# A change to a kernel

A Trainium2 kernel in raw Bass for eight cores. Each change is traced through the code before it is run; then its result is given, and at the end why.

## The inputs

From the reference program:

~~~python
kernel_name = 'mk_seq_postln_d1_jaxref_1024_d92851'
def setup_inputs(seed: int = 0):
    np.random.seed(seed)
    _w = jnp.asarray
    def _L0_attn_setup():
        import jax, jax.numpy as jnp
        import numpy as np
        import math
        D_MODEL = 1024
        N_HEADS = 16
        D_K = D_MODEL // N_HEADS
        MAX_REL = 32
        key = jax.random.key(seed)
        ks = jax.random.split(key, 8)
        B, S = (8, 1024)
        x = jax.random.normal(ks[0], (B, S, D_MODEL), dtype=jnp.float32)
        scale = 1.0 / math.sqrt(D_MODEL)
        Wq = jax.random.normal(ks[1], (D_MODEL, D_MODEL), dtype=jnp.float32) * scale
        Wk = jax.random.normal(ks[2], (D_MODEL, D_MODEL), dtype=jnp.float32) * scale
        Wv = jax.random.normal(ks[3], (D_MODEL, D_MODEL), dtype=jnp.float32) * scale
        Wo = jax.random.normal(ks[4], (D_MODEL, D_MODEL), dtype=jnp.float32) * scale
        b_o = jnp.zeros((D_MODEL,), dtype=jnp.float32)
        rel_k_emb = jax.random.normal(ks[5], (2 * MAX_REL + 1, D_K), dtype=jnp.float32) * 0.02
        rel_v_emb = jax.random.normal(ks[6], (2 * MAX_REL + 1, D_K), dtype=jnp.float32) * 0.02
        return {'x': x, 'Wq': Wq, 'Wk': Wk, 'Wv': Wv, 'Wo': Wo, 'b_o': b_o, 'rel_k_emb': rel_k_emb, 'rel_v_emb': rel_v_emb}
    _L0_attn_in = _L0_attn_setup()
    def _L0_ffn_setup():
        import jax, jax.numpy as jnp
        import numpy as np
        B, S, D_MODEL, D_HIDDEN = (4, 2048, 1024, 4096)
        def act_quant(x):
            scale = 127.0 / jnp.clip(jnp.max(jnp.abs(x), axis=-1, keepdims=True), 1e-05)
            return jnp.clip(jnp.round(x * scale), -128, 127) / scale
        def weight_quant(w):
            scale = 1.0 / jnp.clip(jnp.mean(jnp.abs(w)), 1e-05)
            return jnp.clip(jnp.round(w * scale), -1, 1) / scale
        def bit_linear(x, w):
            xq = x + jax.lax.stop_gradient(act_quant(x) - x)
            wq = w + jax.lax.stop_gradient(weight_quant(w) - w)
            return jnp.einsum('bsd,hd->bsh', xq, wq)
        def depthwise_conv1d(x_bcl, w, b):
            y = jax.lax.conv_general_dilated(x_bcl, w, window_strides=(1,), padding=[(1, 1)], dimension_numbers=('NCH', 'OIH', 'NCH'), feature_group_count=x_bcl.shape[1])
            return y + b[None, :, None]
        key = jax.random.key(seed)
        ks = jax.random.split(key, 5)
        lim1 = 1.0 / np.sqrt(D_MODEL)
        lim2 = 1.0 / np.sqrt(D_HIDDEN)
        limc = 1.0 / np.sqrt(3.0)
        return {'x': jax.random.normal(ks[0], (B, S, D_MODEL), dtype=jnp.float32), 'w1': jax.random.uniform(ks[1], (D_HIDDEN, D_MODEL), jnp.float32, -lim1, lim1), 'conv_w': jax.random.uniform(ks[2], (D_HIDDEN, 1, 3), jnp.float32, -limc, limc), 'conv_b': jax.random.uniform(ks[3], (D_HIDDEN,), jnp.float32, -limc, limc), 'w2': jax.random.uniform(ks[4], (D_MODEL, D_HIDDEN), jnp.float32, -lim2, lim2)}
    _L0_ffn_in = _L0_ffn_setup()
    _d = {
        "L0_attn_x": _L0_attn_in["x"],
        "L0_attn_Wq": _L0_attn_in["Wq"],
        "L0_attn_Wk": _L0_attn_in["Wk"],
        "L0_attn_Wv": _L0_attn_in["Wv"],
        "L0_attn_Wo": _L0_attn_in["Wo"],
        "L0_attn_b_o": _L0_attn_in["b_o"],
        "L0_attn_rel_k_emb": _L0_attn_in["rel_k_emb"],
        "L0_attn_rel_v_emb": _L0_attn_in["rel_v_emb"],
        "L0_ffn_w1": _L0_ffn_in["w1"],
        "L0_ffn_conv_w": _L0_ffn_in["conv_w"],
        "L0_ffn_conv_b": _L0_ffn_in["conv_b"],
        "L0_ffn_w2": _L0_ffn_in["w2"],
    }
    _x0 = _d["L0_attn_x"]
    _d["L0_attn_x"] = jax.random.normal(jax.random.fold_in(jax.random.key(seed), 1), (8, 2048, 1024), dtype=_x0.dtype)
    del _x0
    return _d
~~~

## The kernel

This version passes the check below. Parts that the changes do not touch are left out, as marked.

~~~python
import numpy as np
import concourse.bass as bass
import concourse.mybir as mybir
from contextlib import ExitStack
from concourse.bass_utils import run_bass_kernel_spmd
F32 = mybir.dt.float32
BF16 = mybir.dt.bfloat16
FP8 = mybir.dt.float8e4
AF = mybir.ActivationFunctionType
ALU = mybir.AluOpType
AX = mybir.AxisListType.X
RND_C = 1.5 * 2 ** 23
LOW = -3.0e38
S, D, H, DH = 2048, 1024, 16, 4096
NT, KC, HC = S // 128, D // 128, DH // 128
NPAIR = 32
LAG = 20
NSTEP = 16 * NPAIR + LAG
NPT = 6
WIN = 192
CW = WIN + 96
CPAD = 8 * CW + 96
LP = 320
USLOT = 4 * 128 * (LP + 1)
FSLOT = 8 * 128 * LP
SB_BYTES = 212832
ABS_AT = 24
WS_AT = 44
class Prog:
    def __init__(self):
        self.nc = bass.Bass("TRN2", target_bir_lowering=False)
        self._dram()
        self._sbuf()
        self._psum()
        self._count()
# ... lines 36 to 56 left out
    def _sbuf(self):
        nc = self.nc
        arena = nc.alloc_sbuf_tensor("arena", [128, SB_BYTES], mybir.dt.uint8)
        base = nc.lookup_mloc(arena).addr
        top = [base]
        def at(name, cols, dtype, alias=None, rows=128):
            n = (cols * mybir.dt.size(dtype) + 31) & ~31
            off = top[0] if alias is None else alias
            if alias is None:
                top[0] += n
            return nc.alloc_sbuf_tensor_at(name, [rows, cols], dtype, offset=off)
        o_kt, o_qt, o_vh, o_vl, o_a = (base + 32768 * i for i in range(5))
        o_w = o_a + 65536
        top[0] = o_w
        self.kt = at("kt", 8 * S, BF16, o_kt)
        self.qt = at("qt", 8 * S, BF16, o_qt)
# ... lines 73 to 78 left out
        K = 1024
        self.pt = at("pt", NPT * 1024, BF16, o_a)
        self.pw = at("pw", 8 * WIN, BF16, o_a + 12 * K)
        self.ut = at("ut", 2 * 1024, BF16, o_a + 15 * K)
        self.mrow = at("mrow", 2 * 512, BF16, o_a + 19 * K)
        self.mcol = at("mcol", 512, BF16, o_a + 21 * K)
        self.rec = at("rec", 512, F32, o_a + 22 * K)
        self.fbuf = at("fbuf", 2 * 8 * WIN, BF16, o_a + 53 * K)
        self.cb = [at("cb%d" % i, CPAD, BF16, o_a + o * K) for i, o in enumerate((24, 59, 48))]
        self.mx = at("mx", 2 * 48, F32, o_a + 29 * K)
        self.m8 = at("m8", 24, F32, o_a + 29 * K + 384)
        self.onesf = at("onesf", 128, F32, o_a + 29 * K + 512)
        self.xr = [at("xr%d" % i, D, F32, o_a + o * K) for i, o in enumerate((24, 0, 4))]
        self.bob = at("bob", D, F32, o_a + 28 * K)
# ... lines 93 to 111 left out
        self.ident = at("ident", 128, BF16)
        self.identf = at("identf", 128, F32)
        self.gk = at("gk", WIN, BF16)
        self.rvd = at("rvd", 128, BF16)
        self.dmix = at("dmix", 64, BF16)
        self.sel = [at("sel%d" % i, 128, BF16) for i in range(3)]
        self.selw = at("selw", WIN, BF16)
        self.onesb = at("onesb", 64, BF16)
        self.rv64 = at("rv64", 64, F32)
        self.rv0 = at("rv0", 64, F32)
# ... lines 122 to 125 left out
        self.st = at("st", 24, F32)
        self.q2 = at("q2", 20, F32)
        assert top[0] - base <= SB_BYTES, top[0] - base
    def _psum(self):
        nc = self.nc
        self.pss = [nc.alloc_psum_tensor("pss%d" % i, [128, 1024], F32) for i in range(3)]
        self.psc = nc.alloc_psum_tensor("psc", [128, 512], F32)
        self.psm = nc.alloc_psum_tensor("psm", [128, 512], F32)
    def bank(self, i):
        if i < 6:
            return self.pss[i // 2][:, (i % 2) * 512:(i % 2) * 512 + 512]
        return self.psc[:, :] if i == 6 else self.psm[:, :]
    def _count(self):
        self.ej, n = {}, 0
# ... lines 140 to 142 left out
        for T in range(NSTEP):
            a, s = divmod(T, 16)
            b, u = divmod(T - LAG, 16)
            if 0 <= b < NPAIR:
                self.ej["S", b, u] = n
                n += 2
            if a + 1 < NPAIR and s < 4:
                self.ej["F", a + 1, s] = n
                n += 1
            if 0 <= b < NPAIR and u < 4:
                self.ej["W", b, u] = n
                n += 1
# ... lines 155 to 157 left out
            if T == WS_AT + 2:
                self.ej["ws", 0, 0] = n
                n += 1
    def rbank(self, j):
        return self.bank(j % 3)
    def ebank(self, j):
        return self.bank(3 + j % 3)
    def window(self, t):
        return (32 if t == 0 else 0), (160 if t == NT - 1 else WIN)
    def kinds(self, g, u):
        r = u - 4 * g
        if r <= -2:
            return ((1, 0, 512),)
        if r >= 3:
            return ((0, 0, 512),)
        c = 128 * (r + 1)
        return tuple(k for k in ((0, 0, c), (2, c, c + 128), (1, c + 128, 512)) if k[1] < k[2])
# ... lines 175 to 191 left out
    def dve_consts(self, e):
# ... lines 193 to 201 left out
        e.memset(self.sel[2][:, 0:96], 1.0)
        e.memset(self.sel[2][:, 96:128], 0.0)
        e.memset(self.dmix[:, :], 0.0)
        e.memset(self.selw[:, :], 0.0)
        e.memset(self.sel[0][:, :], 0.0).then_inc(s["c_set"], 1)
        e.wait_ge(s["c_set"], 2)
        for r in (0, 64):
            e.memset(self.sel[2][r:r + 2, 96:128], 1.0)
            e.memset(self.sel[0][r:r + 2, :], 1.0)
            e.memset(self.selw[r:r + 2, :], 1.0)
        e.wait_ge(s["c_in"], 16 * 5)
        e.tensor_scalar(self.gk[:, 0:128], bass.AP(self.rkt, 0, [[65, 128], [0, 128]]),
                        self.rkt[:, 64:65], None, ALU.subtract)
# ... lines 215 to 218 left out
    def gp_consts(self, e):
        s = self.sem
        e.wait_ge(s["c_set"], 2)
        e.affine_select(self.ident[:, :], self.ident[:, :], [[-1, 128]],
                        ALU.is_equal, 0.0, base=0, channel_multiplier=1)
        e.affine_select(self.identf[:, :], self.identf[:, :], [[-1, 128]],
                        ALU.is_equal, 0.0, base=0, channel_multiplier=1).then_inc(s["c_ident"], 1)
    def gp_load(self, e):
        s = self.sem
        def weight(dst, src, sem):
            for i in range(4):
                e.dma_start(out=dst[:, i * 2048:(i + 1) * 2048],
                            in_=bass.AP(src, i * 256 * D, [[D, 128], [128 * D, 2], [1, D]])
                            ).then_inc(s[sem], 16)
        def columns(nb):
            for i in range(2):
                e.dma_start(out=bass.AP(self.xt, i * 4 * S + nb * 512, [[KC * S, 128], [S, 4], [1, 512]]),
                            in_=bass.AP(self.xt_in, i * 512 * S + nb * 512, [[S, 128], [128 * S, 4], [1, 512]])
                            ).then_inc(s["x_in%d" % nb], 16)
# ... lines 238 to 274 left out
    def on_act(self, i):
        return i < ABS_AT and i % 2 == 0
    def proj_free(self, e, i):
        if self.on_act(i):
            e.wait_ge(self.sem["proj_act"], i // 2 + 1)
        else:
            e.wait_ge(self.sem["proj_dve"], sum(1 for k in range(i + 1) if not self.on_act(k)))
    def proj_dst(self, i):
        t, nb, p = (self.kt if i < 32 else self.qt), (i % 32) // 8, i % 8
        return t[:, p * S + nb * 512: p * S + nb * 512 + 512]
    def act_proj(self, e):
        s = self.sem
        for i in range(0, ABS_AT, 2):
            e.wait_ge(s["proj_ps"], i + 1)
            e.activation(self.proj_dst(i), self.bank(i % 8), AF.Copy,
                         scale=1.0 if i < 32 else 0.125).then_inc(s["proj_act"], 1)
        for i in range(64):
            e.wait_ge(s["a_in%d" % (i % 3)], 16 * (i // 3 + 1))
            w = self.wst[:, i % 3 * 1024: i % 3 * 1024 + 1024]
            e.activation(w, w, AF.Abs, accum_out=self.wsum[:, i:i + 1]).then_inc(s["w_abs"], 1)
    def sp_abs(self, e):
        s = self.sem
        e.wait_ge(s["z_out"], 16 * 5)
        e.wait_ge(s["wq_in"], 64)
        for i in range(64):
            if i >= 3:
                e.wait_ge(s["w_abs"], i - 2)
            self.load_w(e, i, s["a_in%d" % (i % 3)])
    def load_w(self, e, i, sem):
        o = self.wst[:, i % 3 * 1024: i % 3 * 1024 + 1024]
        if i < 32:
            kc, c = i // 4, i % 4 * 1024
            e.dma_start(out=o, in_=self.w1_in[kc * 128:(kc + 1) * 128, c:c + 1024]).then_inc(sem, 16)
        else:
            hc = i - 32
            e.dma_start(out=o, in_=self.w2_in[hc * 128:(hc + 1) * 128, :]).then_inc(sem, 16)
    def dve_proj(self, e):
        s = self.sem
        for i in range(64):
# ... lines 314 to 319 left out
            e.tensor_scalar(self.proj_dst(i), self.bank(i % 8), 1.0 if i < 32 else 0.125, None,
                            ALU.mult).then_inc(s["proj_dve"], 1)
        for i in range(64, 96):
            tt, hf = (i - 64) // 2, i % 2
# ... lines 324 to 330 left out
    def q0(self, pr):
        return (pr % 8) * S + (pr // 8) * 512
    def pe_rel(self, e, pr, i):
        s = self.sem
        j = self.ej["F", pr, i]
        if j >= 3:
            e.wait_ge(s["e_done"], j - 2)
        hs = slice(i // 2 * 64, i // 2 * 64 + 64)
        for k in range(2):
            q = self.q0(pr) + (i % 2 * 2 + k) * 128
            m = e.matmul(self.ebank(j)[:, k * WIN:(k + 1) * WIN], self.qt[hs, q:q + 128], self.gk[hs, :],
                         start=(k == 0), stop=(k == 1))
        m.then_inc(s["e_ps"], 1)
    def pe_first(self, e, T):
        s = self.sem
        pr, st = divmod(T, 16)
        tl, c = divmod(st, 4)
        t = (pr // 8) * 4 + tl
        w0, w1 = self.window(t)
        base = 128 * t - 32
        a, b = max(base + w0, 512 * c), min(base + w1, 512 * c + 512)
        if st == 0:
            e.wait_ge(s["c_skew%d" % (pr % 3)], 32 * (pr // 3 + 1))
        last = [None, None]
        for hp in range(2):
            j = 2 * T + hp
            if j >= 3:
                e.wait_ge(s["mx"], j - 2)
            hs = slice(hp * 64, hp * 64 + 64)
            p = (pr % 8) * S
            last[hp] = e.matmul(self.rbank(j), self.qt[hs, p + t * 128: p + t * 128 + 128],
                                self.kt[hs, p + c * 512: p + c * 512 + 512], start=True, stop=a >= b)
        if a < b:
            for hp in range(2):
                cb = 96 + (hp * 4 + tl) * CW + a - base
                last[hp] = e.matmul(self.rbank(2 * T + hp)[:, a - 512 * c: b - 512 * c], self.ident[:, :],
                                    self.cb[pr % 3][:, cb: cb + b - a], start=False, stop=True)
        for hp in range(2):
            last[hp].then_inc(s["r_ps"], 1)
    def pe_second(self, e, pr, u):
        s = self.sem
        g, p = pr // 8, (pr % 8) * S
        j = self.ej["S", pr, u]
        q = self.q0(pr)
        last = [None, None]
        for hp in range(2):
            if j + hp >= 3:
                e.wait_ge(s["e_done"], j + hp - 2)
            hs = slice(hp * 64, hp * 64 + 64)
            e.matmul(self.ebank(j + hp), self.kt[hs, p + u * 128: p + u * 128 + 128],
                     self.qt[hs, q:q + 512], start=True, stop=False)
        for tl in range(4):
            d = u - 4 * g - tl
            if abs(d) > 1:
                continue
            for hp in range(2):
                cb = (hp * 4 + tl) * CW + 128 * (d + 1)
                e.matmul(self.ebank(j + hp)[:, tl * 128:tl * 128 + 128],
                         self.cb[pr % 3][:, cb:cb + 128], self.ident[:, :], start=False, stop=False)
        if u == 0:
            e.wait_ge(s["e_done"], self.ej["M", pr, 0] + 1)
        for kind, c0, c1 in self.kinds(g, u):
            for hp in range(2):
                r = slice(hp * 64, hp * 64 + 64)
                o = pr % 2 * 512
                last[hp] = e.matmul(self.ebank(j + hp)[:, c0:c1], self.sel[kind][r, :],
                                    self.mrow[r, o + c0:o + c1], start=False, stop=(c1 == 512))
        for hp in range(2):
            last[hp].then_inc(s["e_ps"], 1)
    def pe_window(self, e, pr, i):
        s = self.sem
        hp = i // 2
        j = self.ej["W", pr, i]
        hs = slice(hp * 64, hp * 64 + 64)
        e.wait_ge(s["e_done"], j - 2)
        for k in range(2):
            tl = i % 2 * 2 + k
            t = (pr // 8) * 4 + tl
            w0, w1 = self.window(t)
            o = self.ebank(j)[:, k * WIN + w0:k * WIN + w1]
            q, kb = self.q0(pr) + tl * 128, (pr % 8) * S + 128 * t - 32
            cb, mr = 96 + (hp * 4 + tl) * CW, pr % 2 * 512 + tl * 128
            e.matmul(o, self.qt[hs, q:q + 128], self.kt[hs, kb + w0:kb + w1], start=True, stop=False)
            e.matmul(o, self.ident[:, :], self.cb[pr % 3][:, cb + w0:cb + w1], start=False, stop=False)
            m = e.matmul(o, self.mrow[hs, mr:mr + 128], self.selw[hs, 0:w1 - w0], start=False, stop=True)
        m.then_inc(s["e_ps"], 1)
    def pe_mrow(self, e, pr):
        s = self.sem
        j = self.ej["M", pr, 0]
        e.wait_ge(s["e_done"], j - 2)
        e.wait_ge(s["m"], 7 * (pr + 1))
        for tl in range(4):
            m = e.matmul(self.ebank(j)[:, tl * 128:tl * 128 + 128], self.mcol[:, tl * 128:tl * 128 + 128],
                         self.ident[:, :], start=True, stop=True)
        m.then_inc(s["e_ps"], 1)
    def pe_av(self, e, pr, u):
        s = self.sem
        e.wait_ge(s["e_done"], self.ej["S", pr, u] + 2)
        if u == 0 and pr:
            e.wait_ge(s["nrm"], pr)
            e.wait_ge(s["ln"], 2 * pr - 1)
        vb, pb = u * D + (pr % 8) * 128, (16 * pr + u) % NPT * 1024
        for kind, c0, c1 in self.kinds(pr // 8, u):
# ... lines 434 to 440 left out
        for hp in range(2):
# ... lines 442 to 444 left out
    def pe_band(self, e, pr):
        s = self.sem
        for hp in range(2):
            e.wait_ge(s["ut%d" % hp], 32 * (pr + 1))
            for blk in range(2):
                ub = hp * 1024 + blk * 512
                m = e.matmul(self.psc[hp * 64:hp * 64 + 64, :], self.rvd[:, blk * 64:blk * 64 + 64],
                             self.ut[:, ub:ub + 512], start=False, stop=(blk == 1))
        m.then_inc(s["av"], 1)
    def pe_attention(self, e):
# ... lines 455 to 462 left out
        for T in range(NSTEP + 1):
            a, st = divmod(T, 16)
            b, u = divmod(T - LAG, 16)
            if 0 <= b < NPAIR:
                self.pe_second(e, b, u)
            if a < NPAIR:
                self.pe_first(e, T)
            if a + 1 < NPAIR and st < 4:
                self.pe_rel(e, a + 1, st)
            if 0 <= b < NPAIR and u < 4:
                self.pe_window(e, b, u)
            if 1 <= a <= NPAIR and st == 2:
                self.pe_mrow(e, a - 1)
            if T == WS_AT + 2:
                j = self.ej["ws", 0, 0]
                e.wait_ge(s["e_done"], j - 2)
                e.wait_ge(s["w_sc"], 1)
                e.matmul(self.ebank(j)[:, 0:2], self.onesf[:, :], self.sw[:, 6:8],
                         start=True, stop=True).then_inc(s["e_ps"], 1)
            if u == 0 and b >= 1:
                self.pe_av(e, b - 1, 15)
                self.pe_band(e, b - 1)
            if 0 <= b < NPAIR and u >= 2:
                if u == 2:
                    self.pe_av(e, b, 0)
                self.pe_av(e, b, u - 1)
    def act_rel(self, e, pr, i):
        s = self.sem
        j = self.ej["F", pr, i]
        e.wait_ge(s["e_ps"], j + 1)
        if pr >= 2 and i == 0:
            e.wait_ge(s["f_out"], 32 * (pr - 1))
        o = ((pr % 2) * 8 + 2 * i) * WIN
        e.activation(self.fbuf[:, o:o + 2 * WIN], self.ebank(j)[:, 0:2 * WIN], AF.Copy).then_inc(s["e_done"], 1)
    def act_exp(self, e, pr, u, hp):
        s = self.sem
        j, n = self.ej["S", pr, u] + hp, 16 * pr + u
        e.wait_ge(s["e_ps"], j + 1)
        if n >= NPT:
            e.wait_ge(s["avs"], n - NPT + 1)
        o = n % NPT * 1024 + hp * 512
        e.activation(self.pt[:, o:o + 512], self.ebank(j), AF.Exp).then_inc(s["e_done"], 1)
    def act_window(self, e, pr, i):
        s = self.sem
        j, hp = self.ej["W", pr, i], i // 2
        e.wait_ge(s["e_ps"], j + 1)
        if i % 2 == 0:
            e.wait_ge(s["u_out%d" % hp], 16 * pr)
        t = (pr // 8) * 4 + i % 2 * 2
        c0, c1 = self.window(t)[0], WIN + self.window(t + 1)[1]
        o = 2 * i * WIN
        e.activation(self.pw[:, o + c0:o + c1], self.ebank(j)[:, c0:c1], AF.Exp).then_inc(s["e_done"], 1)
    def act_mrow(self, e, pr):
        s = self.sem
        j = self.ej["M", pr, 0]
        e.wait_ge(s["e_ps"], j + 1)
        if pr >= 2:
            e.wait_ge(s["av"], pr - 1)
        o = pr % 2 * 512
        e.activation(self.mrow[:, o:o + 512], self.ebank(j), AF.Copy).then_inc(s["e_done"], 1)
    def act_ln(self, e, pr):
        s = self.sem
        e.wait_ge(s["avs"], 16 * pr + 16)
        if pr:
            e.wait_ge(s["nrm"], pr)
        e.activation(self.rec[:, :], self.psm[:, :], AF.Ln).then_inc(s["ln"], 1)
    def act_inv(self, e, pr):
        s = self.sem
        e.wait_ge(s["ln"], 2 * pr + 1)
        e.activation(self.rec[:, :], self.rec[:, :], AF.Exp, scale=-1.0).then_inc(s["ln"], 1)
    def act_attention(self, e):
        s = self.sem
# ... lines 535 to 537 left out
        for T in range(NSTEP + 2):
            a, st = divmod(T, 16)
            b, u = divmod(T - LAG, 16)
            if 0 <= b < NPAIR:
                self.act_exp(e, b, u, 0)
            if u == 1 and b >= 1:
                self.act_ln(e, b - 1)
            if 0 <= b < NPAIR:
                self.act_exp(e, b, u, 1)
            if u == 1 and b >= 1:
                self.act_inv(e, b - 1)
            if a + 1 < NPAIR and st < 4:
                self.act_rel(e, a + 1, st)
            if 0 <= b < NPAIR and u < 4:
                self.act_window(e, b, u)
            if 1 <= a <= NPAIR and st == 2:
                self.act_mrow(e, a - 1)
            if T == WS_AT + 2:
                j = self.ej["ws", 0, 0]
                e.wait_ge(s["e_ps"], j + 1)
                e.activation(self.sw[:, 8:10], self.ebank(j)[:, 0:2], AF.Copy).then_inc(s["e_done"], 1)
    def mxcol(self, pr, hp, tl, c):
        return ((pr % 2 * 2 + hp) * 4 + tl) * 6 + c
    def dve_max(self, e, T):
        s = self.sem
        pr, st = divmod(T, 16)
        tl, c = divmod(st, 4)
        g = pr // 8
        edge = 128 * (4 * g + tl) - 32
        for hp in range(2):
            j = 2 * T + hp
            b = self.rbank(j)
            o = self.mxcol(pr, hp, tl, 0)
            e.wait_ge(s["r_ps"], j + 1)
            k = min(max(edge - 512 * c, 0), 512)
            if k:
                r = e.reduce_max(self.mx[:, o + c:o + c + 1], b[:, 0:k], axis=AX)
            if k < 512:
                n = o + c + (2 if tl == 0 else 1) if k == 0 else o + g + 1
                r = e.reduce_max(self.mx[:, n:n + 1], b[:, k:512], axis=AX)
            r.then_inc(s["mx"], 1)
    def dve_rowmax(self, e, pr):
        s, g = self.sem, pr // 8
        k = 7 * pr
        far, near, m = (self.m8[:, 8 * i:8 * i + 8] for i in range(3))
        mx = self.mx[:, pr % 2 * 48:pr % 2 * 48 + 48].rearrange("p (t c) -> p t c", c=6)
        dl = bass.AP(self.cb[pr % 3], 96, [[CPAD, 128], [CW, 8]])
        def col(i):
            return bass.AP(self.mcol, i, [[512, 128], [64, 2], [128, 4]])
        e.wait_ge(s["mx"], 32 * (pr + 1))
        if pr:
            e.wait_ge(s["m"], 7 * pr)
        e.reduce_max(far, mx[:, :, 0:g + 1], axis=AX).then_inc(s["m"], 1)
        e.reduce_max(near, mx[:, :, g + 1:6], axis=AX).then_inc(s["m"], 1)
        e.wait_ge(s["m"], k + 1)
        e.tensor_add(far, far, dl).then_inc(s["m"], 1)
        if pr:
            e.wait_ge(s["e_ps"], self.ej["M", pr - 1, 0] + 1)
        e.tensor_copy(col(2), dl.rearrange("p (h t) -> p h t", t=4)).then_inc(s["m"], 1)
        e.wait_ge(s["m"], k + 3)
        e.tensor_max(m, far, near).then_inc(s["m"], 1)
        e.wait_ge(s["m"], k + 5)
        e.tensor_scalar(col(0), m.rearrange("p (h t) -> p h t", t=4), -1.0, None, ALU.mult).then_inc(s["m"], 1)
        e.wait_ge(s["m"], k + 6)
        e.scalar_tensor_tensor(col(1), m.rearrange("p (h t) -> p h t", t=4), -1.0, col(0), ALU.mult,
                               ALU.subtract).then_inc(s["m"], 1)
    def dve_normalise(self, e, pr):
        s = self.sem
        e.wait_ge(s["av"], pr + 1)
        e.wait_ge(s["ln"], 2 * pr + 2)
        q = self.q0(pr)
        e.tensor_mul(self.qt[:, q:q + 512], self.psc[:, :], self.rec[:, :]).then_inc(s["nrm"], 1)
    def dve_attention(self, e):
        s = self.sem
# ... lines 612 to 616 left out
        e.memset(self.mx[:, :], LOW)
        e.memset(self.pw[:, :], 0.0).then_inc(s["a_set"], 1)
        e.wait_ge(s["a_set"], 1)
        for T in range(NSTEP + 2):
            a, st = divmod(T, 16)
            b, u = divmod(T - LAG, 16)
            if a < NPAIR:
                if st == 0 and a in (16, 24):
                    g = a // 8
                    e.wait_ge(s["m"], 7 * a)
                    e.memset(bass.AP(self.mx, g, [[96, 128], [48, 2], [24, 2]]), LOW).then_inc(s["mlow"], 1)
                    e.wait_ge(s["mlow"], g - 1)
                if st == 0 and a >= 2:
                    e.wait_ge(s["m"], 7 * (a - 1))
                self.dve_max(e, T)
                if st == 15:
                    self.dve_rowmax(e, a)
# ... lines 634 to 646 left out
    def dve_wscale(self, e):
        s, sw = self.sem, self.sw
        e.wait_ge(s["e_done"], self.ej["ws", 0, 0] + 1)
        e.tensor_scalar(sw[:, 0:2], sw[:, 8:10], 1.0 / (D * DH), 1e-5, ALU.mult,
                        ALU.max).then_inc(s["w_sc"], 2)
        e.wait_ge(s["w_sc"], 3)
        e.reciprocal(sw[:, 2:4], sw[:, 0:2]).then_inc(s["w_sc"], 1)
        e.tensor_scalar(sw[:, 4:6], sw[:, 0:2], 1.0 / 127.0, None, ALU.mult).then_inc(s["w_sc"], 1)
    def gp_ternary(self, e):
        s = self.sem
# ... lines 657 to 660 left out
        for i in range(64):
# ... lines 662 to 665 left out
            e.wait_ge(s["w_in%d" % m], 16 * (i // 3 + 1))
            e.tensor_scalar(w, w, self.sw[:, c:c + 1], RND_C, ALU.mult, ALU.add).then_inc(s["w_tern"], 1)
            e.wait_ge(s["w_tern"], 3 * i + 1)
            e.tensor_scalar(w, w, RND_C, -1.0, ALU.subtract, ALU.max).then_inc(s["w_tern"], 1)
            e.wait_ge(s["w_tern"], 3 * i + 2)
            e.tensor_scalar(o, w, 1.0, None, ALU.min).then_inc(s["w_tern"], 1)
            e.wait_ge(s["w_tern"], 3 * i + 3)
            if i < 32:
# ... lines 674 to 681 left out
    def sp_rel_out(self, e, pr, hp):
        s = self.sem
        e.wait_ge(s["e_done"], self.ej["F", pr, 2 * hp + 1] + 1)
        if pr >= 2 and hp == 0:
            e.wait_ge(s["c_skew%d" % ((pr - 2) % 3)], 32 * ((pr - 2) // 3 + 1))
        par = pr % 2
        e.dma_start(out=bass.AP(self.f_d, par * FSLOT + hp * 4 * 128 * LP, [[LP, 128], [128 * LP, 4], [1, WIN]]),
                    in_=bass.AP(self.fbuf, (par * 8 + 4 * hp) * WIN, [[16 * WIN, 128], [WIN, 4], [1, WIN]])
                    ).then_inc(s["f_out"], 16)
    def sp_rel_back(self, e, pr):
        s, par = self.sem, pr % 2
        e.wait_ge(s["f_out"], 32 * (pr + 1))
        if pr >= 3:
            e.wait_ge(s["av"], pr - 2)
        for hp in range(2):
            e.dma_start(out=bass.AP(self.cb[pr % 3], 96 + 4 * hp * CW, [[CPAD, 128], [CW, 4], [1, WIN]]),
                        in_=bass.AP(self.f_d, par * FSLOT + hp * 4 * 128 * LP + 127,
                                    [[LP - 1, 128], [128 * LP, 4], [1, WIN]])).then_inc(s["c_skew%d" % (pr % 3)], 16)
    def sp_window(self, e, pr, hp):
        s, par = self.sem, pr % 2
        e.wait_ge(s["e_done"], self.ej["W", pr, 2 * hp + 1] + 1)
        if pr == 24 and hp == 0:
            e.wait_ge(s["a_set"], 2)
        if pr >= 2:
            e.wait_ge(s["ut%d" % hp], 32 * (pr - 1))
        e.dma_start(out=bass.AP(self.u_d, (par * 2 + hp) * USLOT + 127, [[LP, 128], [128 * (LP + 1), 4], [1, WIN]]),
                    in_=bass.AP(self.pw, hp * 4 * WIN, [[8 * WIN, 128], [WIN, 4], [1, WIN]])
                    ).then_inc(s["u_out%d" % hp], 16)
    def sp_band(self, e, pr, hp):
        s, par = self.sem, pr % 2
        e.wait_ge(s["u_out%d" % hp], 16 * (pr + 1))
        if pr:
            e.wait_ge(s["av"], pr)
        for blk in range(2):
            o = hp * 1024 + blk * 512
            e.dma_start(out=self.ut[:, o:o + 512],
                        in_=bass.AP(self.u_d, (par * 2 + hp) * USLOT + blk * 128, [[LP + 1, 512], [1, 128]]),
                        transpose=True).then_inc(s["ut%d" % hp], 16)
    def sp_attention(self, e):
        s = self.sem
        e.wait_ge(s["proj_dve"], 96 - ABS_AT // 2)
        e.wait_ge(s["a_set"], 1)
        for hp in range(2):
# ... lines 725 to 739 left out
    def gp_oproj(self, e):
        s = self.sem
        e.wait_ge(s["bo_in"], 16)
        for tt in range(NT):
            x = self.xr[tt % 3][:, :]
            e.wait_ge(s["xr_in%d" % (tt % 3)], 16 * (tt // 3 + 1))
            e.tensor_add(x, x, self.bob[:, :]).then_inc(s["xb"], 1)
    def sp_oproj(self, e):
        s = self.sem
        e.wait_ge(s["av"], NPAIR)
        e.dma_start(out=self.bob[:, :], in_=bass.AP(self.bo_in, 0, [[0, 128], [1, D]])).then_inc(s["bo_in"], 16)
        for tt in range(3):
# ... lines 752 to 756 left out
        e.dma_start(out=self.cbi[:, :], in_=self.cb_in[:, :]).then_inc(s["cwb_in"], 16)
        e.wait_ge(s["nrm"], NPAIR)
        for i in range(4):
            e.dma_start(out=self.w1q[:, i * 8192:(i + 1) * 8192],
                        in_=self.w1q_d[:, i * 8192:(i + 1) * 8192]).then_inc(s["w1q_in"], 16)
        for tt in range(NT):
# ... lines 763 to 766 left out
            e.dma_start(out=self.xqt[:, :].rearrange("p (k t) -> p k t", t=S)[:, :, tt * 128:(tt + 1) * 128],
                        in_=self.xq[:, tt % 2 * D: tt % 2 * D + D], transpose=True).then_inc(s["xqt%d" % (tt % 2)], 16)
            if tt + 3 < NT:
                e.wait_ge(s["x1_out%d" % (tt % 3)], 16 * (tt // 3 + 1))
                e.dma_start(out=self.xr[tt % 3][:, :],
                            in_=self.x_in[(tt + 3) * 128:(tt + 4) * 128, :]).then_inc(s["xr_in%d" % (tt % 3)], 16)
    def pe_oproj(self, e):
        s = self.sem
        e.wait_ge(s["wo_in"], 64)
        e.wait_ge(s["nrm"], NPAIR)
        for tt in range(NT):
            if tt >= 3:
# ... lines 779 to 786 left out
    def dve_norm1(self, e):
        s, st = self.sem, self.st
        for tt in range(NT):
# ... lines 790 to 803 left out
            e.wait_ge(s["n1"], k + 3)
            e.tensor_scalar(x, x, st[:, 12:13], st[:, 14:15], ALU.subtract, ALU.mult).then_inc(s["n1"], 1)
            e.wait_ge(s["n1"], k + 4)
            e.tensor_reduce(st[:, 15:16], x, axis=AX, op=ALU.max,
                            apply_absolute_value=True).then_inc(s["n1"], 1)
            e.wait_ge(s["n1"], k + 5)
            e.tensor_scalar(st[:, 16:17], st[:, 15:16], 1e-5, None, ALU.max).then_inc(s["n1"], 1)
# ... lines 811 to 821 left out
    def f1bank(self, f):
        return (self.pss[0][:, 0:512], self.pss[0][:, 512:1024], self.pss[1][:, 0:512])[f % 3]
    def f2bank(self, tl):
        return (self.pss[1][:, 512:1024], self.pss[2][:, 0:512], self.pss[2][:, 512:1024], self.psc[:, :])[tl]
    def sp_w2(self, e, q):
        s = self.sem
        if q >= 3:
            e.wait_ge(s["f2"], q - 2)
        c = q % 8 * 4096
        e.dma_start(out=self.w2s[:, q % 3 * 4096: q % 3 * 4096 + 4096],
                    in_=self.w2q_d[:, c:c + 4096]).then_inc(s["w2_in%d" % (q % 3)], 16)
# ... lines 833 to 855 left out
        for tl in range(4):
            e.wait_ge(s["out%d" % tl], 64)
    def pe_f1(self, e, f):
        s = self.sem
        b, hc = f // HC, f % HC
        if f >= 3:
            e.wait_ge(s["cv"], 2 * (f - 2))
        for kc in range(KC):
            m = e.matmul(self.f1bank(f), self.w1q[:, kc * DH + hc * 128: kc * DH + hc * 128 + 128],
                         self.xqt[:, kc * S + b * 512: kc * S + b * 512 + 512],
                         start=(kc == 0), stop=(kc == KC - 1))
        m.then_inc(s["f1"], 1)
# ... lines 868 to 889 left out
        for tl in range(4):
# ... lines 891 to 894 left out
        for tl in range(4):
# ... lines 896 to 919 left out
    def act_ident(self, e, f):
        s = self.sem
        b, hc = f // HC, f % HC
        e.wait_ge(s["f1"], f + 1)
        if b:
            e.wait_ge(s["q"], HC * (b - 1) + hc // 2 * 2 + 2)
        e.activation(self.h2[:, hc * 512:(hc + 1) * 512], self.f1bank(f), AF.Identity,
                     bias=self.cbi[:, hc:hc + 1], scale=self.cw[:, HC + hc:HC + hc + 1]).then_inc(s["id"], 1)
    def act_silu(self, e, b, j):
        s = self.sem
        e.wait_ge(s["hl"], 8 * b + j + 1)
        h = self.h2[:, j * 2048:(j + 1) * 2048]
        e.activation(h, h, AF.Silu).then_inc(s["si"], 1)
# ... lines 933 to 945 left out
    def act_sd2(self, e, b):
        s = self.sem
        e.wait_ge(s["n2"], 13 * b + 8)
        e.activation(self.n2s[:, 8:12], bass.AP(self.n2s, 1, [[16, 128], [2, 4]]), AF.Sqrt,
                     bias=self.epsc[:, :]).then_inc(s["sd2"], 1)
    def act_norm1(self, e):
        s = self.sem
        for tt in range(NT):
            e.wait_ge(s["n1"], 9 * tt + 2)
            e.activation(self.st[:, 20:21], self.st[:, 13:14], AF.Sqrt,
                         bias=self.epsc[:, :]).then_inc(s["sd1"], 1)
# ... lines 957 to 1017 left out
        for st in range(2):
# ... lines 1019 to 1029 left out
    def dve_out(self, e, b, hf):
        s = self.sem
        e.wait_ge(s["f2"], 8 * b + 4 * hf + 4)
        for tl in range(4):
            if hf == 0:
                e.wait_ge(s["y_in%d" % tl], 16 * (b + 1))
            y = self.y[:, tl * D + hf * 512: tl * D + hf * 512 + 512]
            e.scalar_tensor_tensor(y, self.f2bank(tl), self.a2[b % 2][:, tl:tl + 1], y, ALU.mult,
                                   ALU.add).then_inc(s["ev"], 1)
    def dve_stats2(self, e, b):
        s, st, n2 = self.sem, self.st, self.n2s
        e.wait_ge(s["ev"], 8 * b + 8)
        for tl in range(4):
            y = self.y[:, tl * D:(tl + 1) * D]
            if tl:
                e.wait_ge(s["n2"], 13 * b + 2 * tl)
            e.bn_stats(st[:, 0:6], y[:, 0:512])
            e.bn_stats(st[:, 6:12], y[:, 512:1024]).then_inc(s["n2"], 1)
            e.wait_ge(s["n2"], 13 * b + 2 * tl + 1)
            e.bn_aggr(n2[:, 2 * tl:2 * tl + 2],
                      st[:, 0:12].rearrange("p (a c) -> p a c", c=6)).then_inc(s["n2"], 1)
    def dve_norm2(self, e, b):
        s, n2 = self.sem, self.n2s
        e.wait_ge(s["sd2"], b + 1)
        e.reciprocal(n2[:, 12:16], n2[:, 8:12]).then_inc(s["n2"], 1)
        e.wait_ge(s["n2"], 13 * b + 9)
        for tl in range(4):
            y = self.y[:, tl * D:(tl + 1) * D]
            e.tensor_scalar(y, y, n2[:, 2 * tl:2 * tl + 1], n2[:, 12 + tl:13 + tl], ALU.subtract,
                            ALU.mult).then_inc(s["n2"], 1)
# ... lines 1060 to 1090 left out
    SEMS = """c_in c_set c_ready c_ident z_out a_set wk_in wq_in wv_in wo_in x_in0 x_in1 x_in2 x_in3
# ... lines 1092 to 1096 left out
    def build(self):
        nc = self.nc
        self.a2 = [self.q2[:, 12:16], self.q2[:, 16:20]]
        with ExitStack() as ctx:
            self.sem = {n: ctx.enter_context(nc.semaphore("s_" + n)) for n in self.SEMS}
            block = ctx.enter_context(nc.Block())
            @block.tensor
            def _(e):
                self.pe_proj(e)
                self.pe_attention(e)
                self.pe_oproj(e)
                self.pe_ffn(e)
            @block.scalar
            def _(e):
                self.act_proj(e)
                self.act_attention(e)
                self.act_norm1(e)
                self.act_ffn(e)
            @block.vector
            def _(e):
                self.dve_consts(e)
                self.dve_proj(e)
                self.dve_attention(e)
                self.dve_norm1(e)
                self.dve_ffn(e)
            @block.sync
            def _(e):
                self.sp_consts(e)
                self.sp_abs(e)
                self.sp_attention(e)
                self.sp_oproj(e)
                self.sp_ffn(e)
            @block.gpsimd
            def _(e):
                self.gp_load(e)
                self.gp_ternary(e)
                self.gp_oproj(e)
        return nc
_PROG_CACHE = {}
def get_nc():
    if "nc" not in _PROG_CACHE:
        _PROG_CACHE["nc"] = Prog().build()
    return _PROG_CACHE["nc"]
# ... lines 1140 to 1168 left out
~~~

## The check

Each version is built for the chip and then run in the instruction-level simulator with its race detector on. The run must end, and the outputs must be finite and agree with the reference within bounds. A version can fail by a data race, a semaphore race, a deadlock, NaN or inf, wrong values, a read of memory that it has not written, or a refusal by the build. The simulator fills memory that was never written with NaN and refuses most reads of bytes that still belong to an earlier tile. The race detector takes semaphore waits and drains, with what follows from them, as order. Queue order serves between TensorE's matmuls and transposes, except in the row-tile case below; on another engine it does not order a compute instruction's write after an earlier compute instruction's read, whatever the distance. It also counts as data races, when nothing orders them, two engines on one PSUM bank and 32-partition quadrant, reads included; two matmuls from different row tiles of one tiling mode into one bank and quadrant; and two Pool instructions in which different Q7 cores both read or both write the same 16 partitions, the cores being counted from each operand's start partition. A wait on an engine's compute instruction covers its earlier compute instructions. Most reads of SBUF or PSUM bytes last written under another tensor's name are refused, padding included.

## Change 1, to the kernel above

~~~diff
--- before.py
+++ after.py
@@ -86,7 +86,7 @@
         self.fbuf = at("fbuf", 2 * 8 * WIN, BF16, o_a + 53 * K)
         self.cb = [at("cb%d" % i, CPAD, BF16, o_a + o * K) for i, o in enumerate((24, 59, 48))]
         self.mx = at("mx", 2 * 48, F32, o_a + 29 * K)
-        self.m8 = at("m8", 24, F32, o_a + 29 * K + 384)
+        self.m8 = at("m8", 32, F32, o_a + 29 * K + 384)
         self.onesf = at("onesf", 128, F32, o_a + 29 * K + 512)
         self.xr = [at("xr%d" % i, D, F32, o_a + o * K) for i, o in enumerate((24, 0, 4))]
         self.bob = at("bob", D, F32, o_a + 28 * K)
@@ -115,7 +115,6 @@
         self.rvd = at("rvd", 128, BF16)
         self.dmix = at("dmix", 64, BF16)
         self.sel = [at("sel%d" % i, 128, BF16) for i in range(3)]
-        self.selw = at("selw", WIN, BF16)
         self.onesb = at("onesb", 64, BF16)
         self.rv64 = at("rv64", 64, F32)
         self.rv0 = at("rv0", 64, F32)
@@ -143,12 +142,12 @@
         for T in range(NSTEP):
             a, s = divmod(T, 16)
             b, u = divmod(T - LAG, 16)
+            if a + 1 < NPAIR and s < 4:
+                self.ej["F", a + 1, s] = n
+                n += 1
             if 0 <= b < NPAIR:
                 self.ej["S", b, u] = n
                 n += 2
-            if a + 1 < NPAIR and s < 4:
-                self.ej["F", a + 1, s] = n
-                n += 1
             if 0 <= b < NPAIR and u < 4:
                 self.ej["W", b, u] = n
                 n += 1
@@ -202,13 +201,11 @@
         e.memset(self.sel[2][:, 0:96], 1.0)
         e.memset(self.sel[2][:, 96:128], 0.0)
         e.memset(self.dmix[:, :], 0.0)
-        e.memset(self.selw[:, :], 0.0)
         e.memset(self.sel[0][:, :], 0.0).then_inc(s["c_set"], 1)
         e.wait_ge(s["c_set"], 2)
         for r in (0, 64):
             e.memset(self.sel[2][r:r + 2, 96:128], 1.0)
             e.memset(self.sel[0][r:r + 2, :], 1.0)
-            e.memset(self.selw[r:r + 2, :], 1.0)
         e.wait_ge(s["c_in"], 16 * 5)
         e.tensor_scalar(self.gk[:, 0:128], bass.AP(self.rkt, 0, [[65, 128], [0, 128]]),
                         self.rkt[:, 64:65], None, ALU.subtract)
@@ -341,62 +338,76 @@
             m = e.matmul(self.ebank(j)[:, k * WIN:(k + 1) * WIN], self.qt[hs, q:q + 128], self.gk[hs, :],
                          start=(k == 0), stop=(k == 1))
         m.then_inc(s["e_ps"], 1)
-    def pe_first(self, e, T):
-        s = self.sem
+    def band_part(self, T):
         pr, st = divmod(T, 16)
         tl, c = divmod(st, 4)
         t = (pr // 8) * 4 + tl
         w0, w1 = self.window(t)
-        base = 128 * t - 32
-        a, b = max(base + w0, 512 * c), min(base + w1, 512 * c + 512)
-        if st == 0:
-            e.wait_ge(s["c_skew%d" % (pr % 3)], 32 * (pr // 3 + 1))
-        last = [None, None]
+        return max(128 * t - 32 + w0, 512 * c), min(128 * t - 32 + w1, 512 * c + 512)
+    def pe_first(self, e, T):
+        s = self.sem
+        pr, st = divmod(T, 16)
+        tl, c = divmod(st, 4)
+        t = (pr // 8) * 4 + tl
+        a, b = self.band_part(T)
         for hp in range(2):
             j = 2 * T + hp
             if j >= 3:
                 e.wait_ge(s["mx"], j - 2)
             hs = slice(hp * 64, hp * 64 + 64)
             p = (pr % 8) * S
-            last[hp] = e.matmul(self.rbank(j), self.qt[hs, p + t * 128: p + t * 128 + 128],
-                                self.kt[hs, p + c * 512: p + c * 512 + 512], start=True, stop=a >= b)
-        if a < b:
-            for hp in range(2):
-                cb = 96 + (hp * 4 + tl) * CW + a - base
-                last[hp] = e.matmul(self.rbank(2 * T + hp)[:, a - 512 * c: b - 512 * c], self.ident[:, :],
-                                    self.cb[pr % 3][:, cb: cb + b - a], start=False, stop=True)
+            m = e.matmul(self.rbank(j), self.qt[hs, p + t * 128: p + t * 128 + 128],
+                         self.kt[hs, p + c * 512: p + c * 512 + 512], start=True, stop=a >= b)
+            if a >= b:
+                m.then_inc(s["r_ps"], 1)
+    def pe_first_band(self, e, T):
+        s = self.sem
+        pr, st = divmod(T, 16)
+        tl, c = divmod(st, 4)
+        a, b = self.band_part(T)
+        if a >= b:
+            return
+        base = 128 * ((pr // 8) * 4 + tl) - 32
+        e.wait_ge(s["c_skew%d" % (pr % 3)], 32 * (pr // 3 + 1))
         for hp in range(2):
-            last[hp].then_inc(s["r_ps"], 1)
+            cb = 96 + (hp * 4 + tl) * CW + a - base
+            e.matmul(self.rbank(2 * T + hp)[:, a - 512 * c: b - 512 * c], self.ident[:, :],
+                     self.cb[pr % 3][:, cb: cb + b - a], start=False, stop=True).then_inc(s["r_ps"], 1)
+    def near(self, pr, u):
+        return [tl for tl in range(4) if abs(u - (pr // 8) * 4 - tl) <= 1]
     def pe_second(self, e, pr, u):
         s = self.sem
         g, p = pr // 8, (pr % 8) * S
         j = self.ej["S", pr, u]
         q = self.q0(pr)
-        last = [None, None]
+        near = self.near(pr, u)
         for hp in range(2):
             if j + hp >= 3:
                 e.wait_ge(s["e_done"], j + hp - 2)
             hs = slice(hp * 64, hp * 64 + 64)
             e.matmul(self.ebank(j + hp), self.kt[hs, p + u * 128: p + u * 128 + 128],
                      self.qt[hs, q:q + 512], start=True, stop=False)
-        for tl in range(4):
-            d = u - 4 * g - tl
-            if abs(d) > 1:
-                continue
-            for hp in range(2):
-                cb = (hp * 4 + tl) * CW + 128 * (d + 1)
-                e.matmul(self.ebank(j + hp)[:, tl * 128:tl * 128 + 128],
-                         self.cb[pr % 3][:, cb:cb + 128], self.ident[:, :], start=False, stop=False)
         if u == 0:
             e.wait_ge(s["e_done"], self.ej["M", pr, 0] + 1)
         for kind, c0, c1 in self.kinds(g, u):
             for hp in range(2):
                 r = slice(hp * 64, hp * 64 + 64)
                 o = pr % 2 * 512
-                last[hp] = e.matmul(self.ebank(j + hp)[:, c0:c1], self.sel[kind][r, :],
-                                    self.mrow[r, o + c0:o + c1], start=False, stop=(c1 == 512))
+                m = e.matmul(self.ebank(j + hp)[:, c0:c1], self.sel[kind][r, :],
+                             self.mrow[r, o + c0:o + c1], start=False, stop=(not near and c1 == 512))
+                if not near and c1 == 512:
+                    m.then_inc(s["e_ps"], 1)
+    def pe_second_band(self, e, pr, u):
+        s = self.sem
+        j = self.ej["S", pr, u]
+        near = self.near(pr, u)
         for hp in range(2):
-            last[hp].then_inc(s["e_ps"], 1)
+            for tl in near:
+                cb = (hp * 4 + tl) * CW + 128 * (u - (pr // 8) * 4 - tl + 1)
+                m = e.matmul(self.ebank(j + hp)[:, tl * 128:tl * 128 + 128],
+                             self.cb[pr % 3][:, cb:cb + 128], self.ident[:, :], start=False, stop=(tl == near[-1]))
+            if near:
+                m.then_inc(s["e_ps"], 1)
     def pe_window(self, e, pr, i):
         s = self.sem
         hp = i // 2
@@ -407,18 +418,28 @@
             tl = i % 2 * 2 + k
             t = (pr // 8) * 4 + tl
             w0, w1 = self.window(t)
-            o = self.ebank(j)[:, k * WIN + w0:k * WIN + w1]
             q, kb = self.q0(pr) + tl * 128, (pr % 8) * S + 128 * t - 32
-            cb, mr = 96 + (hp * 4 + tl) * CW, pr % 2 * 512 + tl * 128
-            e.matmul(o, self.qt[hs, q:q + 128], self.kt[hs, kb + w0:kb + w1], start=True, stop=False)
-            e.matmul(o, self.ident[:, :], self.cb[pr % 3][:, cb + w0:cb + w1], start=False, stop=False)
-            m = e.matmul(o, self.mrow[hs, mr:mr + 128], self.selw[hs, 0:w1 - w0], start=False, stop=True)
+            e.matmul(self.ebank(j)[:, k * WIN + w0:k * WIN + w1], self.qt[hs, q:q + 128],
+                     self.kt[hs, kb + w0:kb + w1], start=(k == 0), stop=False)
+    def pe_window_band(self, e, pr, i):
+        s = self.sem
+        j = self.ej["W", pr, i]
+        w = [self.window((pr // 8) * 4 + i % 2 * 2 + k) for k in range(2)]
+        if w[0] == w[1]:
+            m = e.matmul(self.ebank(j)[:, 0:2 * WIN].rearrange("p (a c) -> p a c", c=WIN), self.ident[:, :],
+                         bass.AP(self.cb[pr % 3], 96 + 2 * i * CW, [[CPAD, 128], [CW, 2], [1, WIN]]),
+                         start=False, stop=True)
+        else:
+            for k in range(2):
+                cb = 96 + (2 * i + k) * CW
+                m = e.matmul(self.ebank(j)[:, k * WIN + w[k][0]:k * WIN + w[k][1]], self.ident[:, :],
+                             self.cb[pr % 3][:, cb + w[k][0]:cb + w[k][1]], start=False, stop=(k == 1))
         m.then_inc(s["e_ps"], 1)
     def pe_mrow(self, e, pr):
         s = self.sem
         j = self.ej["M", pr, 0]
         e.wait_ge(s["e_done"], j - 2)
-        e.wait_ge(s["m"], 7 * (pr + 1))
+        e.wait_ge(s["m"], 8 * (pr + 1))
         for tl in range(4):
             m = e.matmul(self.ebank(j)[:, tl * 128:tl * 128 + 128], self.mcol[:, tl * 128:tl * 128 + 128],
                          self.ident[:, :], start=True, stop=True)
@@ -463,14 +484,20 @@
         for T in range(NSTEP + 1):
             a, st = divmod(T, 16)
             b, u = divmod(T - LAG, 16)
+            if a + 1 < NPAIR and st < 4:
+                self.pe_rel(e, a + 1, st)
             if 0 <= b < NPAIR:
                 self.pe_second(e, b, u)
             if a < NPAIR:
                 self.pe_first(e, T)
-            if a + 1 < NPAIR and st < 4:
-                self.pe_rel(e, a + 1, st)
             if 0 <= b < NPAIR and u < 4:
                 self.pe_window(e, b, u)
+            if 0 <= b < NPAIR:
+                self.pe_second_band(e, b, u)
+            if a < NPAIR:
+                self.pe_first_band(e, T)
+            if 0 <= b < NPAIR and u < 4:
+                self.pe_window_band(e, b, u)
             if 1 <= a <= NPAIR and st == 2:
                 self.pe_mrow(e, a - 1)
             if T == WS_AT + 2:
@@ -508,10 +535,12 @@
         e.wait_ge(s["e_ps"], j + 1)
         if i % 2 == 0:
             e.wait_ge(s["u_out%d" % hp], 16 * pr)
-        t = (pr // 8) * 4 + i % 2 * 2
-        c0, c1 = self.window(t)[0], WIN + self.window(t + 1)[1]
-        o = 2 * i * WIN
-        e.activation(self.pw[:, o + c0:o + c1], self.ebank(j)[:, c0:c1], AF.Exp).then_inc(s["e_done"], 1)
+        for k in range(2):
+            n = 2 * i + k
+            w0, w1 = self.window((pr // 8) * 4 + n % 4)
+            a = e.activation(self.pw[:, n * WIN + w0:n * WIN + w1], self.ebank(j)[:, k * WIN + w0:k * WIN + w1],
+                             AF.Exp, bias=self.m8[:, 24 + n:25 + n])
+        a.then_inc(s["e_done"], 1)
     def act_mrow(self, e, pr):
         s = self.sem
         j = self.ej["M", pr, 0]
@@ -538,6 +567,8 @@
         for T in range(NSTEP + 2):
             a, st = divmod(T, 16)
             b, u = divmod(T - LAG, 16)
+            if a + 1 < NPAIR and st < 4:
+                self.act_rel(e, a + 1, st)
             if 0 <= b < NPAIR:
                 self.act_exp(e, b, u, 0)
             if u == 1 and b >= 1:
@@ -546,8 +577,6 @@
                 self.act_exp(e, b, u, 1)
             if u == 1 and b >= 1:
                 self.act_inv(e, b - 1)
-            if a + 1 < NPAIR and st < 4:
-                self.act_rel(e, a + 1, st)
             if 0 <= b < NPAIR and u < 4:
                 self.act_window(e, b, u)
             if 1 <= a <= NPAIR and st == 2:
@@ -578,15 +607,15 @@
             r.then_inc(s["mx"], 1)
     def dve_rowmax(self, e, pr):
         s, g = self.sem, pr // 8
-        k = 7 * pr
-        far, near, m = (self.m8[:, 8 * i:8 * i + 8] for i in range(3))
+        k = 8 * pr
+        far, near, m, neg = (self.m8[:, 8 * i:8 * i + 8] for i in range(4))
         mx = self.mx[:, pr % 2 * 48:pr % 2 * 48 + 48].rearrange("p (t c) -> p t c", c=6)
         dl = bass.AP(self.cb[pr % 3], 96, [[CPAD, 128], [CW, 8]])
         def col(i):
             return bass.AP(self.mcol, i, [[512, 128], [64, 2], [128, 4]])
         e.wait_ge(s["mx"], 32 * (pr + 1))
         if pr:
-            e.wait_ge(s["m"], 7 * pr)
+            e.wait_ge(s["m"], 8 * pr)
         e.reduce_max(far, mx[:, :, 0:g + 1], axis=AX).then_inc(s["m"], 1)
         e.reduce_max(near, mx[:, :, g + 1:6], axis=AX).then_inc(s["m"], 1)
         e.wait_ge(s["m"], k + 1)
@@ -597,10 +626,12 @@
         e.wait_ge(s["m"], k + 3)
         e.tensor_max(m, far, near).then_inc(s["m"], 1)
         e.wait_ge(s["m"], k + 5)
+        if pr:
+            e.wait_ge(s["e_done"], self.ej["W", pr - 1, 3] + 1)
+        e.tensor_scalar(neg, m, -1.0, None, ALU.mult).then_inc(s["m"], 1)
         e.tensor_scalar(col(0), m.rearrange("p (h t) -> p h t", t=4), -1.0, None, ALU.mult).then_inc(s["m"], 1)
-        e.wait_ge(s["m"], k + 6)
-        e.scalar_tensor_tensor(col(1), m.rearrange("p (h t) -> p h t", t=4), -1.0, col(0), ALU.mult,
-                               ALU.subtract).then_inc(s["m"], 1)
+        e.wait_ge(s["m"], k + 7)
+        e.tensor_sub(col(1), neg.rearrange("p (h t) -> p h t", t=4), col(0)).then_inc(s["m"], 1)
     def dve_normalise(self, e, pr):
         s = self.sem
         e.wait_ge(s["av"], pr + 1)
@@ -623,11 +654,11 @@
             if a < NPAIR:
                 if st == 0 and a in (16, 24):
                     g = a // 8
-                    e.wait_ge(s["m"], 7 * a)
+                    e.wait_ge(s["m"], 8 * a)
                     e.memset(bass.AP(self.mx, g, [[96, 128], [48, 2], [24, 2]]), LOW).then_inc(s["mlow"], 1)
                     e.wait_ge(s["mlow"], g - 1)
                 if st == 0 and a >= 2:
-                    e.wait_ge(s["m"], 7 * (a - 1))
+                    e.wait_ge(s["m"], 8 * (a - 1))
                 self.dve_max(e, T)
                 if st == 15:
                     self.dve_rowmax(e, a)
~~~

### Trace

1. Hunks in order.
- `m8` grows from 24 to 32 F32 columns at `o_a + 29K + 384`.
- `selw` and its two memsets go.
- `_count` numbers F before S.
- `pe_first` splits into a base part and `pe_first_band`; `c_skew` waits move to the band part.
- `pe_second` splits into base plus mrow, and `pe_second_band`; `e_ps` is raised by whichever ends the group.
- `pe_window` splits; k=1 uses `start=False`; the mrow/selw matmul goes; `pe_window_band` may do both windows in one matmul.
- `m` counts 8 per pair in place of 7.
- PE and ACT issue orders change.
- `act_window` becomes two activations with bias `m8[:, 24+n]`.
- `dve_rowmax` adds `neg`, a wait on `e_done`, and a `tensor_sub`.

2. Space. `mx` takes 2*48*4 = 384 bytes, so `m8` begins right behind it; 32*4 = 128 bytes ends at 29K+512, exactly where `onesf` starts. `cb0` has CPAD = 2400, or 4800 bytes from 24K, ending below 29K. Dropping `selw` lowers the running top. No printed line after the change names `selw`.

3. Does the event numbering match PE and ACT order? With LAG 20, u = (st-4) mod 16, so u<4 means st 4..7, while F needs st<4 and M needs st=2. F and W never share a step. An F step numbers F=j, S=j+1, j+2, then M. PE issues `pe_rel`, second, first, window, second_band, first_band, window_band, mrow. `e_ps` therefore rises F, S0, S1, M, or S0, S1, W. ACT does rel, exp0, exp1, window, mrow. All agree; where M stands in `_count` is left out, but M and W cannot meet.

4. Is `e_ps` raised exactly once per S event? `near` is nonempty for r = u-4g in -1..4. For r <= -2 and r >= 5, `kinds` has a single range ending at 512, so the mrow matmul raises it for hp 0, then hp 1. For r = 3 and 4, `kinds` is also single, but `near` holds tl 2,3 and tl 3, so only the band raises it. For r=0, near is 0,1, with one increment per hp after the last tl. One each.

5. Can the delayed increments deadlock? In a W step, S takes j, j+1 and W takes j+2; `e.wait_ge(s["e_done"], j - 2)` in W terms asks that event j-1 be finished, the previous step's last. All that step's PE work is already issued. `pe_first` at T, hp 1, waits `mx >= 2T-1`, which is hp 0 of T-1, whose `r_ps` was raised in step T-1. The DVE work before that comes from T-2 or earlier; its normalise call is left out, but the printed chain it waits on (`av`, raised by `pe_band` at u=0, and `ln`, ACT at u=1) is earlier PE output. No cycle appears in the printed lines.

6. Banks. Events j, j+1, j+2 take three different banks by j%3, so W's base matmuls do not touch S's open groups. In `pe_first`, 2T and 2T+1 use different rbanks, and a band matmul finishes before its `r_ps`. The 64-row base of hp and its own sel matmul share a row tile; hp 0 and hp 1 are in separate banks. The band matmuls use all 128 rows, not another row tile of the 64-row mode. DVE reads a bank only after its own `r_ps`.

7. Does `start=(k == 0)` leave k=1 accumulating on stale data? The Trainium skill's PSUM page states that a `first_mm` matmul clears the bits of the whole 2 KiB bank for the quadrants it writes. k=0 writes 128 partitions, so the k=1 columns from 192 find clear bits and overwrite, then the band adds. This also mends a split-phase hazard: a second `first_mm` at k=1 would have cleared k=0's bits before its band came.

8. `pe_window_band` shape. Equal windows occur only for (0,192) pairs; t=0 gives (32,192) against (0,192), and t=15 gives (0,160), so the edge pairs take separate matmuls. Combined N = 384 <= 512. The source index 2i+k equals hp*4+tl, as i=2hp+i%2. The last column for i=3 is 96+7*288+192 = 2304 < 2400, and `sp_rel_back` writes all 192 columns of each window.

9. Does anything now read `cb` before `c_skew`? `pe_first` base reads only qt and kt. The band of tl=0 waits `32*(pr//3+1)` before its first read; every pair has such a step. `pe_second_band` and `pe_window_band` for pr come from T=16pr+20 on, behind that PE wait. `dve_rowmax` reads `dl` after `mx` of all 32 tiles, which follow the band matmuls. Overwriting by pr+3 waits `av >= pr+1`, raised after the last band read.

10. `m` sequence with k=8pr: far k+1, near k+2, add k+3, copy k+4, max k+5, neg k+6, col0 k+7, sub k+8. `wait k+5` guards neg and col0; `wait k+7` guards the sub, which reads both. Printed waiters use 8: `pe_mrow`, the rowmax entry, the `mlow` guard, the mx reuse guard. Whether a left-out line counts `m` is not visible.

11. Is the bias read ordered? `neg` of pr is written at T=16pr+15. `pe_mrow` at 16pr+18 waits `m >= 8(pr+1)`, ACT's `act_mrow` waits on its `e_ps`, and `act_window` of pr starts at 16pr+20 on the same ACT queue after that wait. Bytes are written under `m8` first. For the next write, DVE waits `e_done >= W(pr-1,3)+1`, a step at T=16pr+7, eight steps earlier, so it neither races nor stalls for ever. The first activation has no increment, but the second's covers it. At the end `bob` overwrites these bytes after `av >= NPAIR`, which follows `ut`, `u_out` and that `e_done`.

12. Values. The removed product added mrow rows 0 and 1, the bf16 high and low parts of -m. The bias adds fp32 -m per query partition; column 24+n is hp*4+tl, the order of `m`. `col(1)` is still -m minus its bf16 part. The Trainium skill's ScalarE page gives `func(scale * in + bias)` with a [128,1] operand, so the bias is legal, and separate column ranges cover the bytes `pw` had before, t=0 and t=15 included.

13. Weighing: no step ends in a fault. The riskiest new access is ACT's read of `neg`, closed by the `m` to `pe_mrow` to `act_mrow` chain and by `e.wait_ge(s["e_done"], self.ej["W", pr - 1, 3] + 1)`. What remains open is the left-out waits. The forecast is a pass.

Verdict before the run: it passes the check (chance of passing: 86 in 100).

### Result

The version passed the check. It also gave the right result on a Trainium2 chip.

## Why change 1 passed

A near version failed with a data race:

~~~text
PsumBankConflict: PSUM bank conflict (core 0): Activation READ(pss2) and the earlier PE WRITE(pss2) both use PSUM bank 5, partitions 0-31, and nothing orders them: the earlier instruction is PE instruction #5084 and engine Activation is only synchronized with PE instructions through #5083.
Prior Instruction I-7029 :  PE Matmult out=[dt.float32@pss2_set+896:[[1024, 128], [1, 128]]] in=[dt.bfloat16@ident_87_set:[[128, 128], [1, 128]], dt.bfloat16@cb1_59_set+1120:[[2400, 128], [1, 128]]] start_tensor_calc=False stop_tensor_calc=True tile_size=(128, 128) tile_position=(0, 0)  update:S[s_e_ps]++1
[cut]
~~~

From that version to this one:

~~~diff
--- before.py
+++ after.py
@@ -143,10 +143,10 @@
             a, s = divmod(T, 16)
             b, u = divmod(T - LAG, 16)
+            if a + 1 < NPAIR and s < 4:
+                self.ej["F", a + 1, s] = n
+                n += 1
             if 0 <= b < NPAIR:
                 self.ej["S", b, u] = n
                 n += 2
-            if a + 1 < NPAIR and s < 4:
-                self.ej["F", a + 1, s] = n
-                n += 1
             if 0 <= b < NPAIR and u < 4:
                 self.ej["W", b, u] = n
@@ -485,10 +485,10 @@
             a, st = divmod(T, 16)
             b, u = divmod(T - LAG, 16)
+            if a + 1 < NPAIR and st < 4:
+                self.pe_rel(e, a + 1, st)
             if 0 <= b < NPAIR:
                 self.pe_second(e, b, u)
             if a < NPAIR:
                 self.pe_first(e, T)
-            if a + 1 < NPAIR and st < 4:
-                self.pe_rel(e, a + 1, st)
             if 0 <= b < NPAIR and u < 4:
                 self.pe_window(e, b, u)
@@ -568,4 +568,6 @@
             a, st = divmod(T, 16)
             b, u = divmod(T - LAG, 16)
+            if a + 1 < NPAIR and st < 4:
+                self.act_rel(e, a + 1, st)
             if 0 <= b < NPAIR:
                 self.act_exp(e, b, u, 0)
@@ -576,6 +578,4 @@
             if u == 1 and b >= 1:
                 self.act_inv(e, b - 1)
-            if a + 1 < NPAIR and st < 4:
-                self.act_rel(e, a + 1, st)
             if 0 <= b < NPAIR and u < 4:
                 self.act_window(e, b, u)
~~~

ACT waits on a count: `act_exp` waits `s["e_ps"], j + 1`. That names the right matmul only if PE raises `e_ps` in the order `_count` numbers. After the split, S raises it late, in `pe_second_band`, whenever `near` is nonempty. In the passing version F is numbered and issued ahead of S, and the band precedes W's, so counts and events match.

The near version numbered S=j, j+1, F=j+2, but PE issued `pe_second`, `pe_first`, `pe_rel`, then the band, so F's increment met S's wait.

The message fits. Offset 896 of pss2 is bank 5, column 384, so tl=3. In cb1, 1120 = 3*288 + 128*2, so hp=0, d=1 and u=4g+4. F shares steps with u=12..15 only, giving g=2, u=12, st=0, probably pr=16 (16%3=1). There `near` is [3], so that single matmul, #5084, closes the group. ACT was ordered only through #5083, probably the last `pe_rel` matmul. The reader is likely `act_exp` with hp 0.

The deciding rule comes from the code (a count, not an identity) and the message. The Trainium skill's PSUM page calls such overlap a hardware error. No chip run of the near version is shown.

The trace in hindsight. The deciding steps are 3 and 4: F, S0, S1, M or S0, S1, W on PE, ACT and in the numbering, with exactly one increment per S event. Step 13 named the `neg` read as the riskiest access; the near version shows that the event order was at least as fragile, and step 3 had closed it.

Step 3 leaned on a left-out line for M's place in `_count`, step 5 on the left-out normalise call, step 10 on unseen `m` waiters. The pass settles these for the simulator, and the combined two-window matmul of step 8 was accepted by the build. The right result on the chip is a separate observation.

To carry over. When a change moves the increment that closes a matmul group to a later place in the issue order, list the increments of each step in that new order and compare them with the event numbering the waiters use.
